# A change to a kernel

A Trainium2 kernel in Tile. Each change is traced through the code before it is run; then its result is given, and at the end why.

## The inputs

The reference program's inputs, by name, type and shape:

~~~text
x: float32 [8, 256, 256]
ctx_2048: float32 [8, 256, 512]
itok_Bx1_68_817: int32 [8, 1]
mask_BxS2_fk1: float32 [8, 256]
mask_BxS2_ik0: int32 [8, 256]
mask_BxS2_if0: int32 [8, 256]
L0_attn_wq_w: float32 [256, 256]
L0_attn_wk_w: float32 [256, 256]
L0_attn_wv_w: float32 [256, 256]
L0_attn_q_norm_w: float32 [256]
L0_attn_k_norm_w: float32 [256]
L0_attn_alpha_w: float32 [1, 16384]
L0_attn_theta_w: float32 [1, 16384]
L0_attn_eta_w: float32 [1, 16384]
L0_attn_mem_w0: float32 [512, 256]
L0_attn_mem_w1: float32 [256, 512]
L0_attn_mem_ln_w: float32 [256]
L0_xattn_W_src: float32 [512, 512]
L0_xattn_b_src: float32 [512]
L0_xattn_W_tgt: float32 [256, 256]
L0_xattn_b_tgt: float32 [256]
L0_xattn_W_out: float32 [256, 512]
L0_xattn_b_out: float32 [256]
L0_ffn_Wg: float32 [8, 256, 256]
L0_ffn_Wu: float32 [8, 256, 256]
L0_ffn_Wd: float32 [8, 256, 256]
L0_ffn_Wr: float32 [256, 8]
L0_ffn_temperature: float32 [1]
L1_attn_W_toP: float32 [256, 128]
L1_attn_W_U: float32 [256, 128, 4]
L1_attn_W_F: float32 [256, 128]
L1_attn_W_V: float32 [128, 4]
L1_attn_W_lam: float32 [128, 64]
L1_attn_B_mat: float32 [128, 64]
L1_attn_C_mat: float32 [64, 128]
L1_attn_W_fromP: float32 [128, 256]
L1_xattn_b: float32 [256]
L1_ffn_router_w: float32 [32, 256]
L1_ffn_router_bias: float32 [32]
L1_ffn_gate_w: float32 [32, 128, 256]
L1_ffn_up_w: float32 [32, 128, 256]
L1_ffn_down_w: float32 [32, 256, 128]
L1_ffn_sgate_w: float32 [512, 256]
L1_ffn_sup_w: float32 [512, 256]
L1_ffn_sdown_w: float32 [256, 512]
L2_attn_Wq: float32 [256, 256]
L2_attn_Wk: float32 [256, 256]
L2_attn_Wv: float32 [256, 256]
L2_attn_Wo: float32 [256, 256]
L2_attn_ln_w: float32 [256]
L2_attn_ln_b: float32 [256]
L2_xattn_b: float32 [1]
L2_ffn_w_gate: int32 [768, 256]
L2_ffn_w_up: int32 [768, 256]
L2_ffn_w_down: int32 [256, 768]
L3_attn_Wq: float32 [256, 256]
L3_attn_bq: float32 [256]
L3_attn_Wk: float32 [256, 256]
L3_attn_bk: float32 [256]
L3_attn_Wv: float32 [256, 256]
L3_attn_bv: float32 [256]
L3_attn_Wo: float32 [256, 256]
L3_attn_bo: float32 [256]
L3_attn_Wq_lsr: float32 [16, 16, 32]
L3_attn_Wk_lsr: float32 [16, 16, 32]
L3_xattn_W_in: float32 [256, 256]
L3_xattn_b_in: float32 [256]
L3_xattn_g_res: float32 [256]
L3_xattn_g_init: float32 [512]
L3_ffn_w1: float32 [256, 1024]
L3_ffn_b1: float32 [1024]
L3_ffn_w2: float32 [1024, 256]
L3_ffn_b2: float32 [256]
~~~

## The kernel

This version passes the check below. Parts that the changes do not touch are left out, as marked.

~~~python
import math
from contextlib import ExitStack
import numpy as np
import concourse.bass as bass
import concourse.tile as tile
from concourse import mybir
from concourse._compat import with_exitstack
from concourse.masks import make_identity
F32 = mybir.dt.float32
I32 = mybir.dt.int32
BF16 = mybir.dt.bfloat16
FP16 = mybir.dt.float16
# ... lines 13 to 17 left out
P = 128
B, S, D = 8, 256, 256
N = B * S
NT = N // P
# ... lines 22 to 31 left out
def k_of(ap, k):
    return ap.rearrange("p (k n) -> p k n", k=k)
# ... lines 34 to 47 left out
class Decoder:
    def __init__(self, ctx, tc, dram, out):
        self.tc, self.nc, self.dram, self.out = tc, tc.nc, dram, out
        nc = self.nc
        pool = lambda name, bufs, **kw: ctx.enter_context(tc.tile_pool(name=name, bufs=bufs, **kw))
        self.const = pool("const", 1)
        self.res = pool("res", 1)
        self.ring = pool("ring", RING)
        self.small = pool("small", 3)
# ... lines 57 to 63 stand in the diff
            nc.sync.dma_start(xb, dram["x"][b].rearrange("(h p) d -> p h d", p=P))
            self.x.append(xb)
        self.xn = self.res.tile([P, NT, D], F32, tag="xn", name="xn")
        self.xnT = self.res.tile([P, 2, N], F32, tag="xnT", name="xnT")
# ... lines 68 to 75 stand in the diff
        self.tri = self.const.tile([P, 3, P], BF16, tag="tri", name="tri")
        nc.gpsimd.tensor_copy(self.tri[:, 0, :], self.ident)
        nc.gpsimd.tensor_copy(self.tri[:, 1:3, :].rearrange("p a s -> p (a s)"), self.cst[:, C_CAUSAL : C_CAUSAL + S])
    def filled(self, name, shape, value):
        t = self.const.tile(shape, F32, tag=name, name=name)
        self.nc.vector.memset(t, value)
        return t
    def weights(self, src, dtype=F32):
        n = src.shape[1]
# ... lines 85 to 89 left out
    def row(self, name, pool, dtype=F32):
        shape = [P, self.dram[name].shape[1]]
        t = pool.tile(shape, dtype, tag=f"row_{name}", name=f"row_{name}", bufs=1)
        self.nc.scalar.dma_start(t, self.dram[name].to_broadcast(shape))
        return t
    def plain(self, name, pool):
        src = self.dram[name]
        t = pool.tile(list(src.shape), F32, tag=f"in_{name}", name=f"in_{name}", bufs=1)
        self.nc.scalar.dma_start(t, src)
        return t
    def banks(self, tc, name):
        ctx = ExitStack()
        pool = lambda n, bufs: ctx.enter_context(
            tc.tile_pool(name=f"{name}_{n}", bufs=bufs, space=PSUM, reuse_waits="tile")
        )
        heads = name in ("l0_xattn", "l1_xattn", "l2_xattn", "l3_attn")
# ... lines 106 to 110 left out
    def turned(self, *shape):
        flat = self.ps_t.tile([P, 512], F32, tag="tp", name="tp")[:, : math.prod(shape)]
        axes = " ".join("abc"[: len(shape)])
        sizes = dict(zip("abc", shape))
        return flat.rearrange(f"p ({axes}) -> p {axes}", **sizes)
    def bank(self, *shape):
        return self.ps_m.tile([P, *shape], F32, tag="mm", name="mm")
    def mm(self, out, *pairs):
        for i, (lhsT, rhs) in enumerate(pairs):
            self.pe(self.nc.tensor.matmul(out, lhsT=lhsT, rhs=rhs, start=i == 0, stop=i == len(pairs) - 1))
    def pe(self, ins):
# ... lines 122 to 128 stand in the diff
        if self.flip and self.pinned != "both":
            self.nc.vector.tensor_copy(dst, src)
        else:
            self.nc.scalar.copy(dst, src)
    def transposed(self, dst, srcs):
        for g in range(0, len(srcs), 4):
            part = srcs[g : g + 4]
            ps = self.ps_t.tile([P, 512], F32, tag="tp", name="tp")
# ... lines 137 to 178 stand in the diff
    def wides(self, pool, name, bufs, dh, ones=()):
        R = 32 if dh == 16 else 64
        out = []
        for i in range(bufs):
            t = pool.tile([P, 2, 512 // R, R], F32, tag=f"{name}{i}", name=f"{name}{i}", bufs=1)
            self.nc.gpsimd.memset(t, 0.0)
            for c in ones:
                self.nc.gpsimd.memset(t[:, :, :, c], 1.0)
            out.append(t)
        return out
    def groups(self, *parts):
        ps = self.turned(len(parts), S)
        for i, (dst, wide, g) in enumerate(parts):
# ... lines 192 to 196 left out
        for i, (dst, wide, g) in enumerate(parts):
            self.nc.scalar.copy(dst, ps[:, i, :])
    def attend(self, pool, nh, dh, prepare, finish, scale=1.0, causal=False):
        nc = self.nc
        R = 32 if dh == 16 else 64
        hp = P // R
        halves = hp == 4
# ... lines 204 to 207 left out
        at = lambda slot, fn: todo.setdefault(slot, []).append(fn)
        state, banks, ps, live_p, sums = {}, {}, {}, {}, {}
# ... lines 210 to 213 left out
        def masked(bank, cols, which):
            out = bank.rearrange("p (x s) -> p x s", s=P)[:, 0 : cols // P + 1 : cols // P, :]
            mask = self.tri[:, which : which + 1, :].to_broadcast([P, 2, P])
# ... lines 217 to 282 left out
        def divide(G):
# ... lines 284 to 290 left out
            for t in range(2):
                self.pe(nc.tensor.transpose(flat[:, t, :], oT[:, t * P : (t + 1) * P], self.ident))
            rden = self.small.tile([P, 2, hp], F32, tag="rden", name="rden")
            self.dve(nc.vector.reciprocal(rden, pt[:, :, :, dh]))
            self.dve(nc.vector.tensor_tensor(
                o[:, :, g * hp * dh : (g + 1) * hp * dh].rearrange("p t (h d) -> p t h d", d=dh),
                pt[:, :, :, :dh], rden.unsqueeze(3).to_broadcast([P, 2, hp, dh]), ALU.mult,
# ... lines 298 to 305 stand in the diff
                if 0 <= G < total // hp:
                    if i == 0:
                        qTs[G] = pool.tile([P, S], F32, tag="qT", name="qT", bufs=8)
                    parts.append((qTs[G], state[G * hp // nh][0], G % 4))
            if parts:
                self.groups(*parts)
        def ready(b, value):
            state[b] = value
        for b in range(B):
            for before, fn in prepare(b):
                at(b * nh - before, lambda b=b, fn=fn: ready(b, fn()))
        count = total // hp
        for G in range(-6, count + 6):
            def together(G=G):
                turn(G + 2, G - 1)
                if 0 <= G - 4 < count:
                    divide(G - 4)
                if 0 <= G - 3 < count:
# ... lines 324 to 330 stand in the diff
            m = n - lag
            if halves:
# ... lines 333 to 337 left out
            for fn in todo.pop(n, ()):
                fn()
            now[0] += 1
        self.pinned = False
# ... lines 342 to 346 left out
    def top_k(self, pool, s, e, k):
# ... lines 348 to 362 left out
        nc.vector.tensor_tensor(count, count, room.unsqueeze(2).to_broadcast([P, NT, e]), ALU.is_le)
# ... lines 364 to 366 left out
    def normalise(self, pool, w, least):
        nc = self.nc
        e = w.shape[2]
        total = pool.tile([P, NT], F32, tag="total", name="total")
        nc.vector.tensor_reduce(total, w, axis=AX.X, op=ALU.add)
# ... lines 372 to 381 stand in the diff
            if i == 0:
                accs[blk] = self.ps_a.tile([P, 4, D], F32, tag="acc", name="acc")
            acc = accs[blk]
            for t in range(4):
                self.pe(nc.tensor.matmul(
                    acc[:, t, :], lhsT=hT[:, t * P : (t + 1) * P], rhs=units[i][2],
                    start=i == 0 and t % 2 == 0, stop=i == len(units) - 1 and t % 2 == 1,
                ))
            if i < len(units) - 1:
                return
            if weight is None:
                for j in range(2):
                    self.add_to_x(2 * blk + j, None, acc[:, 2 * j : 2 * j + 2, :])
            else:
                for j in range(4):
# ... lines 397 to 403 stand in the diff
                self.mm(g, *[(gate[:, k, :], self.xnT[:, k, cols]) for k in range(2)])
                self.mm(u, *[(up[:, k, :], self.xnT[:, k, cols]) for k in range(2)])
                hT = pool.tile([P, 512], F32, tag="hT", name="hT", bufs=2)
                nc.scalar.activation(hT, g, AF.Silu)
                nc.vector.tensor_tensor(hT, hT, u, ALU.mult)
                if last:
                    narrow(*last)
                last = blk, i, hT
                yield
        narrow(*last)
        yield
    def l0_attn(self):
# ... lines 416 to 422 stand in the diff
            new = lambda tag, *shape: one.tile([P, *shape], F32, tag=tag, name=tag)
            twice = lambda tag, *shape: two.tile([P, *shape], F32, tag=tag, name=tag)
            small = lambda tag, *shape: few.tile([P, *shape], F32, tag=tag, name=tag)
            w0T, w1T, w1 = new("w0T", 2, 512), new("w1T", 4, D), new("w1", 2, 512)
            nc.scalar.dma_start(w0T, k_of(dram["l0a_w0T"], 2))
            nc.scalar.dma_start(w1T, k_of(dram["l0a_w1T"], 4))
            nc.scalar.dma_start(w1, k_of(dram["l0a_w1"], 2))
            ln = self.row("l0a_ln", one)
            qnw, knw = self.row("l0a_qnw", one), self.row("l0a_knw", one)
            s0, s1, sl = new("s0", 2, 512), new("s1", 4, D), new("sl", D)
            root, minus = new("root", 1), new("minus", 4)
# ... lines 434 to 443 left out
            def bank(*shape):
                flat = self.bank(512)[:, : math.prod(shape)]
                return flat.rearrange("p (a b) -> p a b", b=shape[1]) if len(shape) > 1 else flat
# ... lines 447 to 454 left out
            for n in range(B + 1):
                if n < B:
                    stats, mv, rstd = small("stats", 2, 6), small("fmv", 2, 2), small("frs", 2)
# ... lines 458 to 462 left out
                if n > 0:
                    b = n - 1
                    mv, rstd = mvs.pop(b)
# ... lines 466 to 470 left out
                    tp = bank(4, P)
# ... lines 472 to 486 left out
            def keys(c):
# ... lines 488 to 509 left out
                for k in range(2):
                    tp = bank(4, P)
# ... lines 512 to 555 left out
            scalar.activation(ab, ab, AF.Sigmoid, scale=1.0 / B)
            vector.tensor_scalar(beta, ab[:, 0], -1.0, 1.0, op0=ALU.mult, op1=ALU.add)
            eta = ab[:, 1]
            def queries(ts):
                for t in ts:
# ... lines 561 to 567 stand in the diff
                        yield
                for u in ts[::4]:
                    ss, rs = small("ss", 4), small("rs", 4)
                    for i in range(4):
                        scalar.activation(self.junk[:, :D], self.xn[:, u + i, :], AF.Square, accum_out=ss[:, i : i + 1])
                    inverse_root(rs, ss, 1.0 / D, 1e-6)
# ... lines 574 to 578 left out
                    for k in range(2):
                        tp = bank(4, P)
# ... lines 581 to 587 left out
            def chunk(c):
                at = lambda a: a[:, c // 2, c % 2 : c % 2 + 1]
# ... lines 590 to 593 left out
                ss, r, a, m, mb = (small(n, 4) for n in ("css", "cr", "ca", "cm", "cb"))
# ... lines 595 to 599 left out
                dw0 = [self.ps_t.tile([P, 512], F32, tag="tp", name="tp") for _ in range(2)]
# ... lines 601 to 603 left out
                def turn(i):
                    tp = bank(4, P)
                    for j in range(4):
                        tensor.transpose(tp[:, j, :], h[:, i, j * P : (j + 1) * P], self.ident)
                    hT[i] = twice("hT", 4, P)
                    scalar.copy(hT[i], tp)
# ... lines 610 to 712 left out
                for k in range(2):
                    tp = bank(4, P)
# ... lines 715 to 720 left out
            for c in range(4):
                train = chunk(c)
                for n in range(10):
# ... lines 724 to 728 left out
                    if c in (1, 2) and 4 <= n < 7:
                        next(made[c + 1])
                    if c == 3 and 4 <= n:
                        next(asked[0], None)
                next(train)
                fill = made[c + 2] if c < 2 else asked[c - 2]
                next(fill)
                next(train)
# ... lines 737 to 745 stand in the diff
                if j == 0:
                    hTs[blk] = new(("sg", "h")[blk % 2], 4, 512)
                scalar.activation(hTs[blk][:, j, :], ps, AF.Silu)
            def answer(blk, i):
                ps = self.ps_t.tile([P, 512], F32, tag="tp", name="tp")[:, :D]
                product(ps, *[(hTs[blk][:, j, i * P : (i + 1) * P], w1T[:, j, :]) for j in range(4)])
                ss, r = small("ass", 1), small("ar", 1)
# ... lines 753 to 780 stand in the diff
        bsrc, btgt, bout = (self.row(f"l0x_b{n}", pool) for n in ("src", "tgt", "out"))
        mcol = self.plain("l0x_mask", pool)
        gone = pool.tile([P, NT], F32, tag="gone", name="gone", bufs=1)
        nc.vector.tensor_scalar(gone, mcol, 0.0, -BIG, op0=ALU.is_equal, op1=ALU.mult)
        qs = self.wides(pool, "q", 3, 32, [32])
        ks = self.wides(pool, "k", 2, 32, [33])
# ... lines 787 to 799 stand in the diff
                kv = self.bank(512)
                cT = live["cT"]
                skv = pool.tile([P, 512], F32, tag="skv", name="skv")
                sq = pool.tile([P, D], F32, tag="sq", name="sq")
# ... lines 804 to 815 stand in the diff
                self.groups(*[(live["kT"][:, i, :], k, i) for i in (g, g + 1)])
                return q, live["kT"], v
            return [
                (11, load), (9, lambda: project(0)), (8, lambda: project(1)),
                (6, lambda: turn(0)), (4, lambda: turn(2)),
            ]
        def finish(b, o, later):
            xT = self.xnT[:, :, b * S : (b + 1) * S]
            oT = pool.tile([P, 2, S], F32, tag="oT", name="oT")
            def out():
                po = self.bank(2, D)
                for t in range(2):
                    ts = slice(t * P, (t + 1) * P)
                    self.mm(
                        po[:, t, :], *[(xT[:, k, ts], wout[:, k, :]) for k in range(2)],
                        *[(oT[:, k, ts], wout[:, 2 + k, :]) for k in range(2)],
                    )
                self.add_to_x(b, None, po)
            later(2, lambda: self.features(oT, o))
            later(3, out)
            return 4
        self.attend(pool, 8, 32, prepare, finish, 1.0 / math.sqrt(32))
# ... lines 838 to 844 stand in the diff
        lg = self.bank(NT, E)
        for t in range(NT):
            self.mm(lg[:, t, :], *[(self.xnT[:, k, t * P : (t + 1) * P], wr[:, k, :]) for k in range(2)])
        new = lambda tag: pool.tile([P, NT, E], F32, tag=tag, name=tag, bufs=1)
# ... lines 849 to 857 left out
        nc.scalar.activation(w, dist, AF.Exp, scale=-1.0 / 0.1)
        nc.scalar.activation(fb, dist, AF.Exp, scale=-1.0 / 0.3)
# ... lines 860 to 867 left out
        nc.vector.tensor_tensor(fb, fb, w, ALU.subtract)
# ... lines 869 to 871 left out
        for e in range(E):
            t = self.weights(dram["l0f_w"][e])
            gate, up, down = (k_of(t[:, 512 * i : 512 * (i + 1)], 2) for i in range(3))
            units = []
# ... lines 876 to 885 stand in the diff
        w2 = self.weights(dram["l1a_w2"])
        wlam, bmat, cmat, wfrom = w2[:, :64], w2[:, 64:128], w2[:, 128:256], w2[:, 256:512]
        wv = self.row("l1a_wv", pool).rearrange("p (n a) -> p n a", a=4)
# ... lines 889 to 893 left out
        for blk in range(4):
# ... lines 895 to 911 left out
            for j in range(2):
                js, cols = slice(64 * j, 64 * j + 64), slice(j * S, (j + 1) * S)
                pc = self.bank(S)
                self.mm(pc, (cmat[js, :], st[js, :]))
                nc.vector.tensor_tensor(tT[:, cols], tT[:, cols], pc, ALU.add)
            for j in range(2):
                po = self.bank(2, D)
# ... lines 919 to 929 stand in the diff
            def start():
                kT = pool.tile([P, 4, S], F32, tag="kT", name="kT", bufs=3)
                nc.sync.dma_start(kT, k_of(dram[f"ctxK{dh}"], 4)[:, :, b * S : (b + 1) * S])
                for j in range(P // R):
                    at = R * j + dh
                    nc.sync.dma_start(kT[at : at + 1], mask[b : b + 1].unsqueeze(1).to_broadcast([1, 4, S]))
                v = pool.tile([P, 2, 256 // dh, R], F32, tag="v", name="v", bufs=3)
                nc.sync.dma_start(v, dram[f"ctxV{dh}"][b].rearrange("(t p) (h r) -> p t h r", p=P, r=R))
                for t in range(2):
                    xt = self.x[b][:, t, :].rearrange("p (h d) -> p h d", d=dh)
                    c = slice(2 * b + t, 2 * b + t + 1)
                    nc.gpsimd.tensor_scalar(
                        q[:, t, :, :dh], xt, mv[:, 2 * b + t, 0:1], rstd[:, c], op0=ALU.subtract, op1=ALU.mult
                    )
                return q, kT, v
            return [(14 if dh == 16 else 7, start)]
        def finish(b, o, later):
            nc.gpsimd.tensor_tensor(self.x[b], self.x[b], o, ALU.add)
            return 3
        self.attend(pool, 256 // dh, dh, prepare, finish)
    def l1_xattn(self, pool):
        nc, dram = self.nc, self.dram
        bias = pool.tile([B, S], F32, tag="bias", name="bias", bufs=1)
        nc.scalar.dma_start(bias, dram["l1x_b"].to_broadcast([B, S]))
# ... lines 954 to 957 left out
        mask = pool.tile([B, S], F32, tag="mask", name="mask", bufs=1)
        nc.vector.tensor_scalar(
# ... lines 960 to 966 stand in the diff
        tiles = N * K // P + E
        hbm, keep = self.hbm, self.between
        xd = hbm.tile([N, D], F32, tag="xd", name="xd")
        yd = hbm.tile([tiles * P, D], F32, tag="yd", name="yd")
        wall = pool.tile([P, E * 768], F32, tag="wall", name="wall", bufs=1)
        shared = [self.weights(dram["l1f_s"][i]) for i in range(2)]
        place = keep.tile([P, NT * K], I32, tag="place", name="place")
# ... lines 974 to 980 stand in the diff
            )
        for c in range(8):
            cols = slice(c * 3072, (c + 1) * 3072)
            tc.keep_in_program_order(nc.sync.dma_start(wall[:, cols], dram["l1f_w"][:, cols]))
        units = []
        for t in shared:
            for j in range(2):
                at = lambda n: t[:, 768 * j + 256 * n : 768 * j + 256 * (n + 1)]
                units.append((k_of(at(0), 2), k_of(at(1), 2), at(2)))
        work = self.expert_steps(pool, units)
        with tc.tile_pool(name="l1f_route", bufs=1, reuse_waits="tile") as route:
            self.pinned = True
            steps = self.route(route, place, token, who, w4)
# ... lines 994 to 1002 left out
        for _ in work:
            pass
        self.results = yd, place, w4
    def expert_results(self, pool, b):
        _, vector, _, gpsimd = self.in_order
        yd, place, w4 = self.results
        K = w4.shape[2]
# ... lines 1010 to 1020 left out
    def gather(self, dst, src, rows, engine=None):
# ... lines 1022 to 1024 left out
    def route(self, pool, place, token, who, w4):
        nc, dram = self.nc, self.dram
        E, K, T = 32, 4, token.shape[1]
# ... lines 1028 to 1062 left out
        at = new("at", NT, E)
        nc.vector.tensor_tensor(at, num.rearrange("p e t -> p t e"), rank, ALU.add)
        nc.vector.scalar_tensor_tensor(at, at, 1.0, top, op0=ALU.add, op1=ALU.mult)
# ... lines 1066 to 1074 left out
        iota = self.cst[:, C_IOTA : C_IOTA + S]
# ... lines 1076 to 1122 left out
        def turn(i):
            xg = pool.tile([P, D], F32, tag="xg", name="xg", bufs=6)
            self.gather(xg, xd, token[:, i : i + 1])
            ps = self.turned(2, P)
            for k in range(2):
                self.pe(nc.tensor.transpose(ps[:, k, :], xg[:, k * P : (k + 1) * P], self.ident))
            xT = pool.tile([P, 2, P], F32, tag="xT", name="xT")
            nc.vector.tensor_copy(xT, ps)
            live[i] = xT
# ... lines 1132 to 1158 left out
        self.pinned = True
# ... lines 1160 to 1163 left out
        self.pinned = False
# ... lines 1165 to 1168 left out
        vector.tensor_reduce(s, blocks, axis=AX.X, op=ALU.max, apply_absolute_value=True)
# ... lines 1170 to 1172 left out
    def e4m3(self, pool, vector, scalar, dst, src):
# ... lines 1174 to 1184 left out
        vector.tensor_tensor(y, y, m, ALU.subtract)
        yield
        for j in range(nb):
            scalar.activation(dst[:, j, :], y[:, j, :], AF.Identity, scale=s[:, j : j + 1])
        yield
    def l2_attn(self, pool):
        nc, dram = self.nc, self.dram
        lnw, lnb = self.row("l2a_lnw", pool), self.row("l2a_lnb", pool)
# ... lines 1193 to 1202 stand in the diff
        rnd = self.slot()
        blocks = lambda a, i: a.rearrange("p (n i) -> p n i", i=P)[:, 4 * i : 4 * i + 4]
        for i in range(4):
            yield from self.e4m3(pool, vector, scalar, blocks(rnd, i), blocks(raw, i))
        r4 = rnd.rearrange("p (w o i) -> p w o i", w=4, o=2)
        for k in range(2):
            for w in range(0, 4, 2):
                tp = self.ps_t.tile([P, 512], F32, tag="tp", name="tp")
# ... lines 1211 to 1214 left out
    def rounded_attention(self, pool, b, wk, lnw, lnb, root):
        tensor, vector, scalar, gpsimd = self.in_order
        small = lambda tag, *shape: self.small.tile([P, *shape], F32, tag=tag, name=tag)
        new = lambda tag, bufs, *shape: pool.tile([P, *shape], F32, tag=tag, name=tag, bufs=bufs)
        def moments(src):
            stats, mv = small("fst", 2, 6), small("fmv", 2, 2)
            for t in range(2):
                vector.bn_stats(stats[:, t, :], src[:, t, :])
                vector.bn_aggr(mv[:, t, :], stats[:, t, :])
            return mv
        def inverse_root(mv):
            rstd = small("frs", 2)
# ... lines 1227 to 1229 left out
        def turned(src):
            tp = self.ps_t.tile([P, 4, P], F32, tag="tp", name="tp")
            for i, block in enumerate(src):
                tensor.transpose(tp[:, i, :], block, self.ident)
            return tp
# ... lines 1235 to 1241 left out
        mv = moments(self.x[b])
        yield
        rstd = inverse_root(mv)
# ... lines 1245 to 1252 left out
        mv = moments(xb)
        yield
        rstd = inverse_root(mv)
# ... lines 1256 to 1261 left out
        tp = turned(of(xb))
# ... lines 1263 to 1268 left out
        pqk, pv, a, q8, scale = {}, {}, {}, {}, {}
# ... lines 1270 to 1304 left out
        tp = turned([a[0][:, i // 2, i % 2, :] for i in range(4)])
# ... lines 1306 to 1309 left out
        tp = turned([a[1][:, i // 2, i % 2, :] for i in range(4)])
# ... lines 1311 to 1313 left out
        ps = self.bank(2, S)
# ... lines 1315 to 1318 left out
        vector.tensor_reduce(nm, ps, axis=AX.X, op=ALU.max)
# ... lines 1320 to 1327 left out
        tp = turned(of(p))
# ... lines 1329 to 1343 left out
        tp = turned(of(o))
        yield
        oT = new("oT", 2, 2, S)
        scalar.copy(flat(oT), tp.rearrange("p i s -> p (i s)"))
        yield
        po = self.bank(2, D)
        for t in range(2):
# ... lines 1351 to 1356 stand in the diff
        nc.scalar.dma_start(bias, dram["l2x_b"].to_broadcast([B, 1]))
        mi = pool.tile([B, S], I32, tag="mi", name="mi", bufs=1)
        nc.scalar.dma_start(mi, dram["mask_i"])
# ... lines 1360 to 1369 stand in the diff
            w = raw.bitcast(F32)
            nc.vector.tensor_scalar_mul(w[:, :1536], raw[:, :1536], 1.0 / 127.0)
            parts.append(w[:, :1536])
        gate, up, down = k_of(parts[0], 2), k_of(parts[1], 2), k_of(parts[2], 6)
        units = []
# ... lines 1375 to 1384 stand in the diff
        wk = k_of(self.weights(dram["l3a_wk"])[:, :1024], 2)
        lsr = self.plain("l3a_lsr", pool)
        bq, bkw = self.plain("l3a_bq", pool), self.plain("l3a_bkw", pool)
        bv, bo = self.row("l3a_bv", pool), self.row("l3a_bo", pool)
        bqv = pool.tile([P, 512], F32, tag="bqv", name="bqv", bufs=1)
        nc.gpsimd.tensor_copy(bqv[:, D:], bv)
        nc.vector.tensor_tensor(
            bkw, bkw, self.cst[:, C_ONE17 : C_ONE17 + 1].to_broadcast([P, 4]), ALU.add
# ... lines 1393 to 1400 left out
        heads = self.cst[:, C_HEADS : C_HEADS + P].unsqueeze(1).to_broadcast([P, 2, P])
# ... lines 1402 to 1411 left out
        two = lambda r: r.unsqueeze(1).to_broadcast([P, 2, D])
# ... lines 1413 to 1442 left out
        def finish(b, o, later):
            oT = pool.tile([P, 2, S], F32, tag="oT", name="oT")
            def out():
                po = self.bank(2, D)
                for t in range(2):
                    self.mm(po[:, t, :], *[(oT[:, k, t * P : (t + 1) * P], wo[:, k, :]) for k in range(2)])
                self.add_to_x(b, None, po)
            later(2, lambda: self.features(oT, o))
            later(4, out)
            return 6
        self.attend(pool, 16, 16, prepare, finish, 1.0 / math.sqrt(32.0), causal=True)
    def l3_xattn(self, pool):
        nc, dram = self.nc, self.dram
# ... lines 1456 to 1489 stand in the diff
        nc.vector.tensor_tensor_scan(end, one[:B, :], lf, -1.0, op0=ALU.mult, op1=ALU.add)
        nc.vector.tensor_scalar(lf, end, 0.0, float(S), op0=ALU.is_lt, op1=ALU.mult)
        nc.vector.tensor_tensor(end, end, lf, ALU.add)
        idx = pool.tile([P, 2, B], F32, tag="idx", name="idx", bufs=1)
        pi = self.bank(2, B)
        for k in range(2):
            nc.tensor.transpose(pi[:, k, :], end[:, k * P : (k + 1) * P], self.ident[:B, :B])
        nc.vector.tensor_copy(idx, pi)
        iota = self.cst[:, C_IOTA : C_IOTA + S]
        decay = k_of(self.cst[:, C_DECAY : C_DECAY + 2 * S], 2)
        for b in range(B):
# ... lines 1501 to 1519 stand in the diff
            nc.vector.tensor_scalar(plug, plug, 0.0, float(S - 1), op0=ALU.max, op1=ALU.min)
            for k in range(2):
                nc.vector.tensor_scalar(
                    hit[:, k, :], plug, self.cst[:, C_PIDX + k : C_PIDX + k + 1], None, op0=ALU.is_equal
                )
            po = self.bank(2, D)
            for t in range(2):
                ts = slice(t * P, (t + 1) * P)
# ... lines 1528 to 1543 stand in the diff
                ps = self.bank(512)
                self.mm(ps, *[(w1[:, k, i * P : (i + 1) * P], self.xnT[:, k, bass.ts(blk, 512)]) for k in range(2)])
                nc.scalar.activation(hT[:, i, :], ps, AF.Relu, bias=b1[:, i : i + 1])
            for j in range(2):
                po = self.bank(2, D)
                for t in range(2):
# ... lines 1550 to 1556 stand in the diff
        for b in range(B):
# ... lines 1558 to 1564 stand in the diff
            with tc.tile_pool(name="l1f_hbm", bufs=1, space=bass.MemoryType.DRAM) as self.hbm:
                self.layers(self.l1_ffn, self.l2_attn)
        self.layers(self.l2_xattn, self.l2_ffn, self.l3_attn, self.l3_xattn, self.l3_ffn)
        self.store()
# ... lines 1569 to 1574 stand in the diff
                    layer(pool)
@with_exitstack
def decoder_kernel(ctx: ExitStack, tc: tile.TileContext, dram, out):
    Decoder(ctx, tc, dram, out).run()
# ... lines 1579 to 1600 left out
def laid_out(i):
    cat = lambda *parts: np.concatenate(parts, axis=1)
    T = lambda a: np.swapaxes(a, -1, -2)
    ctx = i["ctx_2048"]
    ctxT = ctx.reshape(N, 512).T
    kw, vw = {}, {}
    for dh, R in ((16, 32), (32, 64)):
# ... lines 1608 to 1625 left out
    both = lambda g, u: np.concatenate([T(g).reshape(-1, 2, P, g.shape[-2]), T(u).reshape(-1, 2, P, g.shape[-2])], axis=3)
# ... lines 1627 to 1703 left out
    dram = {
        k[3:]: nc.dram_tensor(k, a.shape, mybir.dt.from_np(a.dtype), kind="ExternalInput").ap()
        for k, a in arrays.items()
    }
# ... lines 1708 to 1712 left out
~~~

## The check

Each version is built for the chip and then run in the instruction-level simulator with its race detector on. The run must end, and the outputs must be finite and agree with the reference within bounds. A version can fail by a data race, a semaphore race, a deadlock, NaN or inf, wrong values, a read of memory that it has not written, or a refusal by the build. The simulator fills memory that was never written with NaN and refuses most reads of bytes that still belong to an earlier tile. Tile gives a tile its slot at its first write; tiles of one tag take their slots in the order in which the code first writes them, while other ready work may be reordered; a deadlock over slots is found when the kernel is built. The race detector takes semaphore waits and drains, with what follows from them, as order. Queue order serves between TensorE's matmuls and transposes, except in the row-tile case below; on another engine it does not order a compute instruction's write after an earlier compute instruction's read, whatever the distance. It also counts as data races, when nothing orders them, two engines on one PSUM bank and 32-partition quadrant, reads included; two matmuls from different row tiles of one tiling mode into one bank and quadrant; and two Pool instructions in which different Q7 cores both read or both write the same 16 partitions, the cores being counted from each operand's start partition. A wait on an engine's compute instruction covers its earlier compute instructions. Most reads of SBUF or PSUM bytes last written under another tensor's name are refused, padding included.

## Change 1, to the kernel above

~~~diff
--- before.py
+++ after.py
@@ -57,7 +57,7 @@
         self.in_order = [InOrder(tc, e) for e in (nc.tensor, nc.vector, nc.scalar, nc.gpsimd)]
         self.flip = 0
         self.side = "left"
-        self.pinned, self.measured = False, None
+        self.pinned, self.next, self.ready = False, None, None
         self.x = []
         for b in range(B):
             xb = self.res.tile([P, 2, D], F32, tag=f"x{b}", name=f"x{b}")
@@ -68,8 +68,8 @@
         self.ident = self.const.tile([P, P], F32, tag="ident", name="ident")
         make_identity(nc, self.ident)
         self.ones = self.filled("ones", [P, P], 1.0)
+        self.minus = self.filled("minus", [P, 2], -0.5)
         self.eps5 = self.filled("eps5", [P, 1], 1e-5)
-        self.eps6 = self.filled("eps6", [P, 1], 1e-6)
         self.junk = self.const.tile([P, 512], F32, tag="junk", name="junk")
         self.cst = self.const.tile([P, C_END], F32, tag="cst", name="cst")
         nc.scalar.dma_start(self.cst, dram["consts"])
@@ -122,7 +122,7 @@
         if self.pinned:
             self.tc.keep_in_program_order(ins)
     def dve(self, ins):
-        if self.pinned == "both":
+        if self.pinned in ("both", "all"):
             self.tc.keep_in_program_order(ins)
     def evac(self, dst, src):
         self.flip ^= 1
@@ -137,42 +137,47 @@
             for i, src in enumerate(part):
                 self.pe(self.nc.tensor.transpose(ps[:, i * P : (i + 1) * P], src, self.ident))
             self.evac(dst[:, g * P : (g + len(part)) * P], ps[:, : len(part) * P])
-    def rsqrt(self, dst, src, scale, eps):
-        self.nc.scalar.activation(dst, src, AF.Sqrt, bias=eps, scale=scale)
-        self.nc.vector.reciprocal(dst, dst)
     def tile_of(self, t):
         return self.x[t // 2][:, t % 2, :]
-    def measure(self, b, h):
-        stats = self.small.tile([P, 6], F32, tag="stats", name="stats")
-        self.dve(self.nc.vector.bn_stats(stats, self.x[b][:, h, :]))
-        self.dve(self.nc.vector.bn_aggr(self.measured[:, 2 * b + h, :], stats))
-    def moments(self):
-        if self.measured is None:
-            self.measured = self.small.tile([P, NT, 2], F32, tag="mv", name="mv", bufs=2)
-            for b in range(B):
-                for h in range(2):
-                    self.measure(b, h)
-        mv, self.measured = self.measured, None
-        rstd = self.small.tile([P, NT], F32, tag="rstd", name="rstd", bufs=1)
-        self.rsqrt(rstd, mv[:, :, 1], 1.0, self.eps5)
-        return mv, rstd
-    def centred(self, dst, src, mv, rstd, t):
-        self.nc.vector.tensor_scalar(
-            dst, src, mv[:, t, 0:1], rstd[:, t : t + 1], op0=ALU.subtract, op1=ALU.mult
-        )
-    def norm(self, transpose=True):
-        mv, rstd = self.moments()
-        for t in range(NT):
-            self.centred(self.xn[:, t, :], self.tile_of(t), mv, rstd, t)
-        if transpose:
-            self.transpose_xn()
-    def transpose_xn(self):
-        for k in range(2):
-            for g in range(4):
-                self.transposed(
-                    self.xnT[:, k, g * 512 : (g + 1) * 512],
-                    [self.xn[:, 4 * g + i, k * P : (k + 1) * P] for i in range(4)],
+    def engines(self):
+        nc, ordered = self.nc, {"all": 4, "both": 2, True: 1, False: 0}[self.pinned]
+        free = nc.tensor, nc.vector, nc.scalar, nc.gpsimd
+        return (*self.in_order[:ordered], *free[ordered:])
+    def follow(self, kind):
+        self.ready, self.next = self.next, None
+        if kind:
+            mv = self.small.tile([P, NT, 2], F32, tag="mv", name="mv", bufs=2)
+            self.next = kind, mv, self.small.tile([P, NT], F32, tag="rstd", name="rstd", bufs=2)
+    def following(self, b, bank=None):
+        if not self.next:
+            return []
+        (scale, eps, whole), mv, rstd = self.next
+        ts = slice(2 * b, 2 * b + 2)
+        def measure(h):
+            _, vector, _, _ = self.engines()
+            stats = self.small.tile([P, 6], F32, tag="stats", name="stats")
+            vector.bn_stats(stats, self.x[b][:, h, :])
+            vector.bn_aggr(mv[:, 2 * b + h, :], stats)
+        def root():
+            _, _, _, gpsimd = self.engines()
+            gpsimd.tensor_scalar(rstd[:, ts], mv[:, ts, 1], scale, eps, op0=ALU.mult, op1=ALU.add)
+            gpsimd.tensor_tensor(rstd[:, ts], rstd[:, ts], self.minus, ALU.pow)
+        def centre():
+            _, vector, _, _ = self.engines()
+            for t in range(2 * b, 2 * b + 2):
+                vector.tensor_scalar(
+                    self.xn[:, t, :], self.tile_of(t), mv[:, t, 0:1], rstd[:, t : t + 1],
+                    op0=ALU.subtract, op1=ALU.mult,
                 )
+        def turn():
+            tensor, _, scalar, _ = self.engines()
+            tp = bank(4, P) if bank else self.turned(4, P)
+            for i in range(4):
+                k, t = i // 2, i % 2
+                tensor.transpose(tp[:, i, :], self.xn[:, 2 * b + t, k * P : (k + 1) * P], self.ident)
+            scalar.copy(self.xnT[:, :, b * S : (b + 1) * S], tp.rearrange("p (k t) s -> p k (t s)", k=2))
+        steps = [lambda: measure(0), lambda: measure(1), root]
+        return steps + [centre, turn] if whole else steps
     def add_to_x(self, b, h, value):
         xt = self.x[b] if h is None else self.x[b][:, h, :]
         self.dve(self.nc.vector.tensor_tensor(xt, xt, value, ALU.add))
@@ -298,8 +303,8 @@
             ))
             if g == 3:
                 done = finish(b, sums.pop(("o", b)), lambda wait, fn: at(now[0] + wait, fn))
-                for t in range(2):
-                    at(now[0] + done + 2 * t, lambda t=t: self.measure(b, t))
+                for wait, fn in zip((0, 2, 3, 6, 8) if halves else (0, 1, 1, 3, 4), self.following(b)):
+                    at(now[0] + done + wait, fn)
         def turn(*Gs):
             parts = []
             for i, G in enumerate(Gs):
@@ -324,7 +329,6 @@
                     blend(G - 3)
             at(G * hp + hp - 1, together)
         self.pinned = "both"
-        self.measured = self.small.tile([P, NT, 2], F32, tag="mv", name="mv", bufs=2)
         now = [min(todo)]
         while todo or now[0] <= total + lag + 1:
             n = now[0]
@@ -372,10 +376,10 @@
         nc.vector.tensor_scalar_max(total, total, least)
         nc.vector.reciprocal(total, total)
         nc.vector.tensor_tensor(w, w, total.unsqueeze(2).to_broadcast([P, NT, e]), ALU.mult)
-    def experts(self, pool, units, weight=None):
-        for _ in self.expert_steps(pool, units, weight):
+    def experts(self, pool, units, weight=None, final=False):
+        for _ in self.expert_steps(pool, units, weight, final):
             pass
-    def expert_steps(self, pool, units, weight=None, blocks=range(4)):
+    def expert_steps(self, pool, units, weight=None, final=False):
         nc = self.nc
         accs, last = {}, None
         def narrow(blk, i, hT):
@@ -397,7 +401,11 @@
                     t = 4 * blk + j
                     xt = self.tile_of(t)
                     nc.vector.scalar_tensor_tensor(xt, acc[:, j, :], weight[:, t, :], xt, op0=ALU.mult, op1=ALU.add)
-        for blk in blocks:
+            if final:
+                for b in (2 * blk, 2 * blk + 1):
+                    for step in self.following(b):
+                        step()
+        for blk in range(4):
             cols = bass.ts(blk, 512)
             for i, (gate, up, _) in enumerate(units):
                 g, u = self.bank(512), self.bank(512)
@@ -416,7 +424,8 @@
         nc, tc, dram = self.nc, self.tc, self.dram
         tensor, vector, scalar, gpsimd = self.in_order
         pool = lambda n: tc.tile_pool(name=f"l0a{n}", bufs=n, reuse_waits="tile")
-        with pool(1) as one, pool(2) as two, pool(3) as few:
+        with pool(1) as one, pool(3) as few, ExitStack() as training:
+            two = training.enter_context(pool(2))
             w = self.weights(dram["l0a_w"])
             wq, wkv = k_of(w[:, :512], 2), k_of(w[:, 512:1536], 2)
             gates = k_of(self.weights(dram["l0a_gates"])[:, :384], 2)
@@ -561,7 +570,7 @@
                     q = self.xn[:, t, :]
                     ps = bank(D)
                     product(ps, *[(self.xnT[:, k, t * P : (t + 1) * P], wq[:, k, :]) for k in range(2)])
-                    sgq = twice("sgq", D)
+                    sgq = few.tile([P, D], F32, tag="sgq", name="sgq", bufs=2)
                     scalar.activation(sgq, ps, AF.Sigmoid)
                     vector.tensor_tensor(q, sgq, ps, ALU.mult)
                     if t % 2 == 1:
@@ -737,9 +746,9 @@
                 for n in range(3):
                     next(fill)
                 left = train
-            self.pinned = "both"
-            self.measured = self.small.tile([P, NT, 2], F32, tag="mv", name="mv", bufs=2)
-            hTs = {}
+            training.close()
+            self.pinned = "all"
+            hTs, steps, later = {}, {}, {}
             def ask(blk, j):
                 ps = bank(512)
                 product(ps, *[(w0T[:, k, j * P : (j + 1) * P], self.xnT[:, k, blk * 512 : (blk + 1) * 512]) for k in range(2)])
@@ -753,28 +762,35 @@
                 scalar.activation(self.junk[:, :D], ps, AF.Square, accum_out=ss)
                 inverse_root(r, ss, 1.0 / D, 1e-6)
                 return ps, r
-            def add(t, ps, r):
-                u = twice("u", D)
+            def add(n, t, ps, r):
+                u = few.tile([P, D], F32, tag="sgq", name="sgq", bufs=2)
                 vector.scalar_tensor_tensor(u, ps, r, ln, op0=ALU.mult, op1=ALU.mult)
                 xt = self.tile_of(t)
                 vector.tensor_tensor(xt, xt, u, ALU.add)
-                self.measure(t // 2, t % 2)
+                if t % 2 == 0:
+                    steps[t // 2] = self.following(t // 2, bank)
+                for step in steps[t // 2][t % 2 : 1 + 2 * (t % 2)]:
+                    step()
+                if t % 2 == 1:
+                    for wait, step in enumerate(steps[t // 2][3:]):
+                        later[n + 1 + wait] = step
             waiting = []
-            for blk in range(5):
+            for blk in range(6):
                 for j in range(4):
+                    n = 4 * blk + j
                     if blk < 4:
                         ask(blk, j)
                     if blk < 2:
                         next(asked[1], None)
-                    if blk > 0:
-                        waiting.append((4 * (blk - 1) + j, *answer(blk - 1, j)))
-                    if len(waiting) > 1:
-                        add(*waiting.pop(0))
-            add(*waiting.pop(0))
+                    if 0 < blk < 5:
+                        waiting.append((n - 4, *answer(blk - 1, j)))
+                    if n in later:
+                        later.pop(n)()
+                    if len(waiting) > (blk < 5):
+                        add(n, *waiting.pop(0))
             self.pinned = False
     def l0_xattn(self, pool):
         nc, dram = self.nc, self.dram
-        self.norm()
         wsrc = k_of(self.weights(dram["l0x_wsrc"]), 4)
         w = self.weights(dram["l0x_w"])
         wtgt, wout = k_of(w[:, :512], 2), k_of(w[:, 512:1536], 4)
@@ -787,13 +803,14 @@
         vs = self.wides(pool, "v", 3, 32, [32])
         two = lambda a: a.unsqueeze(1).to_broadcast([P, 2, a.shape[1]])
         heads = lambda a: a.rearrange("p (h d) -> p h d", d=32)
+        gpsimd = self.in_order[3]
         def prepare(b):
             q, k, v = qs[b % 3], ks[b % 2], vs[b % 3]
             live = {}
             def load():
                 live["cT"] = cT = pool.tile([P, 4, S], F32, tag="cT", name="cT")
-                nc.gpsimd.dma_start(cT, k_of(dram["ctxT"], 4)[:, :, b * S : (b + 1) * S])
-                nc.gpsimd.tensor_tensor(self.x[b], self.x[b], two(bout), ALU.add)
+                nc.sync.dma_start(cT, k_of(dram["ctxT"], 4)[:, :, b * S : (b + 1) * S])
+                gpsimd.tensor_tensor(self.x[b], self.x[b], two(bout), ALU.add)
             def project(t):
                 m = slice(2 * b + t, 2 * b + t + 1)
                 at = b * S + t * P
@@ -804,12 +821,12 @@
                 self.mm(kv, *[(cT[:, i, t * P : (t + 1) * P], wsrc[:, i, :]) for i in range(4)])
                 self.dve(nc.vector.tensor_tensor(skv, kv, bsrc, ALU.add))
                 for dst, src in ((k, skv[:, :D]), (v, skv[:, D:])):
-                    nc.gpsimd.tensor_scalar_mul(dst[:, t, :, :32], heads(src), mcol[:, m])
-                nc.gpsimd.tensor_copy(k[:, t, :, 32], gone[:, m].to_broadcast([P, 8]))
+                    gpsimd.tensor_scalar_mul(dst[:, t, :, :32], heads(src), mcol[:, m])
+                gpsimd.tensor_copy(k[:, t, :, 32], gone[:, m].to_broadcast([P, 8]))
                 pq = self.bank(D)
                 self.mm(pq, *[(self.xnT[:, i, at : at + P], wtgt[:, i, :]) for i in range(2)])
                 self.dve(nc.vector.tensor_tensor(sq, pq, btgt, ALU.add))
-                nc.gpsimd.tensor_scalar_mul(q[:, t, :, :32], heads(sq), mcol[:, m])
+                gpsimd.tensor_scalar_mul(q[:, t, :, :32], heads(sq), mcol[:, m])
             def turn(g):
                 if g == 0:
                     live["kT"] = pool.tile([P, 4, S], F32, tag="kT", name="kT", bufs=3)
@@ -838,7 +855,6 @@
     def l0_ffn(self, pool):
         nc, dram = self.nc, self.dram
         E = 8
-        self.norm()
         wr = k_of(self.plain("l0f_wr", pool), 2)
         temp = self.row("l0f_temp", pool)
         nc.vector.reciprocal(temp, temp)
@@ -876,10 +892,9 @@
             for i in range(2):
                 cols = slice(i * P, (i + 1) * P)
                 units.append((gate[:, :, cols], up[:, :, cols], down[:, i, :]))
-            self.experts(pool, units, w[:, :, e : e + 1])
+            self.experts(pool, units, w[:, :, e : e + 1], final=e == E - 1)
     def l1_attn(self, pool):
         nc, dram = self.nc, self.dram
-        self.norm()
         w = self.weights(dram["l1a_w"])
         wp, wf = k_of(w[:, :256], 2), k_of(w[:, 256:512], 2)
         wu = w[:, 512:1536].rearrange("p (k n a) -> p k n a", k=2, a=4)
@@ -919,11 +934,12 @@
                 for t in range(2):
                     self.mm(po[:, t, :], (tT[:, j * S + t * P : j * S + (t + 1) * P], wfrom))
                 self.add_to_x(2 * blk + j, None, po)
-    def memory(self, pool, dh, mask, scale):
+                for step in self.following(2 * blk + j):
+                    step()
+    def memory(self, pool, dh, mask):
         nc, dram = self.nc, self.dram
         R = 32 if dh == 16 else 64
-        mv, rstd = self.moments()
-        nc.vector.tensor_scalar_mul(rstd, rstd, scale)
+        _, mv, rstd = self.ready
         qs = self.wides(pool, "q", 3, dh, [dh])
         def prepare(b):
             q = qs[b % 3]
@@ -960,7 +976,7 @@
             mask, self.cst[:B, C_IOTA : C_IOTA + S], lens, -1.0e12, op0=ALU.is_ge, op1=ALU.mult
         )
         nc.vector.tensor_tensor(mask, mask, bias, ALU.add)
-        self.memory(pool, 16, mask, 0.25)
+        self.memory(pool, 16, mask)
     def l1_ffn(self, pool):
         nc, tc, dram = self.nc, self.tc, self.dram
         E, K = 32, 4
@@ -974,7 +990,6 @@
         token = pool.tile([P, tiles], I32, tag="token", name="token", bufs=1)
         who = pool.tile([1, P], I32, tag="who", name="who", bufs=1)
         w4 = keep.tile([P, NT, K], F32, tag="w4", name="w4")
-        self.norm()
         for b in range(B):
             nc.sync.dma_start(
                 xd[b * S : (b + 1) * S].rearrange("(h p) d -> p h d", p=P), self.xn[:, 2 * b : 2 * b + 2, :]
@@ -1193,10 +1208,12 @@
         root = pool.tile([P, 2], F32, tag="root", name="root", bufs=1)
         nc.gpsimd.memset(root, -0.5)
         wT = self.slot()
+        self.pinned = "all"
         staggered(
             (0, self.rounded_weights(pool, wT)),
             *((10 * b, self.rounded_attention(pool, b, k_of(wT, 2), lnw, lnb, root)) for b in range(B)),
         )
+        self.pinned = False
     def rounded_weights(self, pool, wT):
         tensor, vector, scalar, _ = self.in_order
         raw = self.weights(self.dram["l2a_w"])
@@ -1351,6 +1368,9 @@
             product(po[:, t, :], *[(oT[:, k, half(t)], wk[:, k, 768:]) for k in range(2)])
         yield
         vector.tensor_tensor(self.x[b], self.x[b], po, ALU.add)
+        for step in self.following(b):
+            step()
+            yield
     def l2_xattn(self, pool):
         nc, dram = self.nc, self.dram
         bias = pool.tile([B, 1], F32, tag="bias", name="bias", bufs=1)
@@ -1360,10 +1380,9 @@
         mask = pool.tile([B, S], F32, tag="mask", name="mask", bufs=1)
         nc.vector.tensor_scalar(mask, mi, 1.0, BIG, op0=ALU.subtract, op1=ALU.mult)
         nc.vector.tensor_scalar(mask, mask, bias, None, op0=ALU.add)
-        self.memory(pool, 32, mask, 32.0**-0.5)
+        self.memory(pool, 32, mask)
     def l2_ffn(self, pool):
         nc, dram = self.nc, self.dram
-        self.norm()
         parts = []
         for i in range(3):
             raw = self.weights(dram["l2f_w"][i], I32)
@@ -1375,10 +1394,9 @@
         for i in range(6):
             cols = slice(i * P, (i + 1) * P)
             units.append((gate[:, :, cols], up[:, :, cols], down[:, i, :]))
-        self.experts(pool, units)
+        self.experts(pool, units, final=True)
     def l3_attn(self, pool):
         nc, dram = self.nc, self.dram
-        self.norm()
         w = self.weights(dram["l3a_w"])
         wq, wo = k_of(w[:, :512], 2), k_of(w[:, 512:1024], 2)
         wqv = k_of(w[:, 1024:2048], 2)
@@ -1456,34 +1474,31 @@
         ctx_sb = []
         for b in range(B):
             c = pool.tile([P, 2, 512], F32, tag=f"ctx{b}", name=f"ctx{b}", bufs=1)
-            nc.gpsimd.dma_start(c, dram["ctx"][b].rearrange("(h p) d -> p h d", p=P))
+            nc.sync.dma_start(c, dram["ctx"][b].rearrange("(h p) d -> p h d", p=P))
             ctx_sb.append(c)
-        self.norm(transpose=False)
         w = self.weights(dram["l3x_w"])
         win = k_of(w[:, :512], 2)
         gcol = self.plain("l3x_gcol", pool)
         for k in range(2):
             nc.vector.tensor_scalar_mul(win[:, k, :], win[:, k, :], gcol[:, k : k + 1])
-        brow = self.plain("l3x_brow", pool)
+        brow = self.row("l3x_brow", pool)
         logp = np.float32(-0.001)
         dt = np.float32(-np.log(-np.expm1(logp)))
         ginit = self.row("l3x_ginit", pool)
         nc.vector.tensor_scalar(
             ginit, ginit, float(np.float32(1.0) / dt), float(dt * np.exp(logp)), op0=ALU.mult, op1=ALU.mult
         )
-        ss = pool.tile([P, 2, NT], F32, tag="ss", name="ss", bufs=1)
+        ss = pool.tile([P, NT], F32, tag="ss", name="ss", bufs=1)
         for t in range(NT):
-            nc.scalar.activation(self.junk[:, :D], self.xn[:, t, :], AF.Square, accum_out=ss[:, 0, t : t + 1])
-            nc.scalar.activation(self.junk, ctx_sb[t // 2][:, t % 2, :], AF.Square, accum_out=ss[:, 1, t : t + 1])
-        self.rsqrt(ss[:, 0, :], ss[:, 0, :], 1.0 / D, self.eps5)
-        self.rsqrt(ss[:, 1, :], ss[:, 1, :], 1.0 / 512, self.eps5)
-        for t in range(NT):
-            nc.vector.tensor_scalar_mul(self.xn[:, t, :], self.xn[:, t, :], ss[:, 0, t : t + 1])
-        self.transpose_xn()
+            nc.scalar.activation(self.junk, ctx_sb[t // 2][:, t % 2, :], AF.Square, accum_out=ss[:, t : t + 1])
+        nc.scalar.activation(ss, ss, AF.Sqrt, bias=self.eps5, scale=1.0 / 512)
+        nc.vector.reciprocal(ss, ss)
         li = pool.tile([B, S], I32, tag="li", name="li", bufs=1)
         nc.scalar.dma_start(li, dram["patch_lens"])
         lf = pool.tile([B, S], F32, tag="lf", name="lf", bufs=1)
         end = pool.tile([B, S], F32, tag="end", name="end", bufs=1)
+        ones16 = pool.tile([P, P], FP16, tag="ones16", name="ones16", bufs=1)
+        nc.vector.memset(ones16, 1.0)
         one = pool.tile([P, S], F32, tag="one", name="one", bufs=1)
         nc.vector.memset(one, 1.0)
         nc.vector.tensor_copy(lf, li)
@@ -1501,19 +1516,20 @@
             u = pool.tile([P, 2, D], F32, tag="u", name="u")
             for t in range(2):
                 nc.vector.scalar_tensor_tensor(
-                    u[:, t, :], ctx_sb[b][:, t, :D], ss[:, 1, 2 * b + t : 2 * b + t + 1], ginit,
+                    u[:, t, :], ctx_sb[b][:, t, :D], ss[:, 2 * b + t : 2 * b + t + 1], ginit,
                     op0=ALU.mult, op1=ALU.mult,
                 )
             pd = self.bank(2, D)
             for t in range(2):
                 self.mm(pd[:, t, :], *[(decay[:, s, t * P : (t + 1) * P], u[:, s, :]) for s in range(t + 1)])
             dep = pool.tile([P, 2, D], F32, tag="dep", name="dep")
-            self.evac(dep, pd)
+            nc.vector.tensor_tensor(dep, pd, brow.unsqueeze(1).to_broadcast([P, 2, D]), ALU.add)
             hit = pool.tile([P, 2, S], F32, tag="hit", name="hit")
+            ends = pool.tile([P, 2, S], FP16, tag="ends", name="ends")
             for k in range(2):
-                nc.vector.tensor_scalar(hit[:, k, :], iota, idx[:, k, b : b + 1], None, op0=ALU.is_equal)
+                nc.vector.tensor_scalar(ends[:, k, :], iota, idx[:, k, b : b + 1], None, op0=ALU.is_equal)
             pc = self.bank(S)
-            self.mm(pc, *[(self.ones, hit[:, k, :]) for k in range(2)])
+            self.mm(pc, *[(ones16, ends[:, k, :]) for k in range(2)])
             plug = pool.tile([P, S], F32, tag="plug", name="plug")
             nc.vector.tensor_scalar_min(plug, pc, 1.0)
             nc.vector.tensor_tensor_scan(plug, one, plug, -1.0, op0=ALU.mult, op1=ALU.add)
@@ -1528,16 +1544,19 @@
                 at = b * S + t * P
                 self.mm(
                     po[:, t, :], *[(self.xnT[:, k, at : at + P], win[:, k, :]) for k in range(2)],
-                    *[(hit[:, k, ts], dep[:, k, :]) for k in range(2)], (self.ones[:1, :], brow),
+                    *[(hit[:, k, ts], dep[:, k, :]) for k in range(2)],
                 )
             self.add_to_x(b, None, po)
+            for step in self.following(b):
+                step()
     def l3_ffn(self, pool):
         nc, dram = self.nc, self.dram
-        self.norm()
         w1 = k_of(self.weights(dram["l3f_w1"]), 2)
         w2 = k_of(self.weights(dram["l3f_w2"]), 8)
         b1 = self.plain("l3f_b1", pool)
-        b2 = self.plain("l3f_b2", pool)
+        b2 = self.row("l3f_b2", pool)
+        for b in range(B):
+            nc.gpsimd.tensor_tensor(self.x[b], self.x[b], b2.unsqueeze(1).to_broadcast([P, 2, D]), ALU.add)
         for blk in range(4):
             hT = pool.tile([P, 8, 512], F32, tag="fh", name="fh")
             for i in range(8):
@@ -1550,7 +1569,6 @@
                     c = (2 * j + t) * P
                     self.mm(
                         po[:, t, :], *[(hT[:, i, c : c + P], w2[:, i, :]) for i in range(8)],
-                        (self.ones[:1, :], b2),
                     )
                 self.add_to_x(2 * blk + j, None, po)
     def store(self):
@@ -1558,7 +1576,14 @@
             self.nc.sync.dma_start(self.out[b].rearrange("(h p) d -> p h d", p=P), self.x[b])
     def run(self):
         tc = self.tc
+        plain, twice = (1.0, 1e-5, True), (1.0 + 1e-5, 1e-10, True)
+        asking = lambda dh: (float(dh), dh * 1e-5, False)
+        self.follows = {
+            "l0_attn": plain, "l0_xattn": plain, "l0_ffn": plain, "l1_attn": asking(16), "l1_xattn": plain,
+            "l2_attn": asking(32), "l2_xattn": plain, "l2_ffn": plain, "l3_attn": twice, "l3_xattn": plain,
+        }
         with self.banks(tc, "l0_attn"):
+            self.follow(plain)
             self.l0_attn()
         self.layers(self.l0_xattn, self.l0_ffn, self.l1_attn, self.l1_xattn)
         with tc.tile_pool(name="between", bufs=1, reuse_waits="tile") as self.between:
@@ -1569,6 +1594,7 @@
     def layers(self, *layers):
         for layer in layers:
             name = layer.__name__
+            self.follow(self.follows.get(name))
             with self.banks(self.tc, name):
                 self.side = "right" if self.side == "left" else "left"
                 with self.tc.tile_pool(name=name, bufs=2, side=self.side, reuse_waits="tile") as pool:
~~~

### Trace

**Step 1. Inventory.**
- Init: `measured` becomes `next, ready`. `eps6` goes and `minus` [P,2] = -0.5 arrives in `const`.
- `dve`: also pins under `"all"`.
- `norm`, `moments`, `rsqrt`, `transpose_xn` go. `engines`, `follow`, `following` come. Tags are `mv` (bufs 2), `rstd` (bufs 1 to 2) and `stats` in `small`, `tp` or `mm` in PSUM, plus `xn` and `xnT`.
- `attend`: the steps go into slots.
- `expert_steps`: `final` replaces `blocks`.
- `l0_attn`: pool `two` closes early; `sgq` and `u` move to `few`, bufs 2; new schedule `later`, six blocks.
- `l0_xattn`: Pool pinned, `cT` loaded from SP.
- `l0_ffn`, `l1_attn`, `memory`, `l1_ffn`, `l2_attn`, `l2_ffn`, `l3_attn`: their norms are replaced.
- `l3_xattn`: SP loads, `brow` as a row, `ss` [P,16], FP16 `ones16` and `ends`.
- `l3_ffn`: bias added to `x` on Pool.
- `run`, `layers`: calls of `follow`.

**Step 2. Does each consumer get its own statistics?** `self.follow(plain)` precedes `l0_attn`. `layers` then runs `self.ready, self.next = self.next, None` per layer. `l1_attn` makes `asking(16)`; `l1_xattn` moves it to `ready`, and `memory` reads `_, mv, rstd = self.ready`. `l2_attn` makes `asking(32)` for `l2_xattn` likewise. `l1_ffn` and `l3_ffn` get None and `following` returns `[]`. Every other layer has the kind that its successor needs: all three of `l1_ffn`, `l2_ffn`, `l3_ffn` are preceded by `plain`, and `l3_xattn` by `twice`. The map matches the removed calls.

**Step 3. The arithmetic.** For dh = 16 the root is (16·var + 16e-5)^-0.5, which is 0.25·(var + 1e-5)^-0.5, the old scale. dh = 32 gives 32^-0.5 likewise. For `twice`, with n² = var/(var+e), the product of the two old roots is 1/sqrt(var + e·var + e²); the tuple (1 + 1e-5, 1e-10) is that. The Pool operands are SBUF [P,2] tiles starting at partition 0, so each core keeps its own 16 partitions. `minus` is written by `filled` before any use. The write of `rstd` and its read by the pow are both Pool; Tile tracks that dependency.

**Step 4. Slots of `mv` and `rstd`.** First writes fall in layer order, one tile a layer. In `l1_xattn` the ready tile (fourth) and the next tile (fifth) live together; the fifth needs the third's slot, whose last readers are the `centre` steps of `l0_ffn`, earlier in the code. Two slots suffice.

**Step 5. `l0_attn` schedule.** At n = 4 `waiting` holds t = 0. At n = 5 t = 1 is appended and `add(5, 0)` runs `steps[0:1]`, one measure. At n = 6 `add(6, 1)` runs `steps[1:3]`, the second measure and the root, and sets `later[7]`, `later[8]`. At n = 8 t = 3 sets 9 and 10, so keys never collide. In the middle, n = 12 adds t = 7 and sets 13 and 14. At n = 19 t = 15 is appended and t = 14 added. At n = 20 `blk < 5` is False, so `len(waiting) > 0` adds t = 15 and sets 21 and 22. The loop reaches 23, so all steps run.

Can `turn` overwrite queries that `ask` still needs? Batch 0 columns 0:256 are rewritten at n = 8, while `ask(0, ·)` read them at n = 0 to 3. Batch 7 is rewritten at n = 22, after the reads at n = 12 to 15. The remaining `asked[1]` work touches the second half, before blocks 2 and 3 ask.

**Step 6. Closing `two`.** Is a tile of it used afterwards? `hTs` takes tags `sg` and `h` from `one`; `w0T` and `w1T` are in `one`; `sgq` and `u` now share one tag in `few`, both [P,256] F32 and consumed within their caller. `train` is not advanced after the loop. The printed part of `queries` uses `few` only; its lines 574 to 578 and 581 to 587 are left out. `two` is the last pool entered, so the close is last-in first-out.

**Step 7. PSUM in `following`.** In `l0_attn` `bank(4, P)` is one 2 KiB bank, filled by four transposes and emptied by one pinned `scalar.copy`. Elsewhere `self.turned(4, P)` has 512 fp32 values, also one bank. With i = 2k + t, the view `p (k t) s -> p k (t s)` matches the [P,2,256] destination. PE, which writes only PSUM, and ACT, which reads it, are legal here, and Tile serialises two engines on one bank. No bank that `turn` takes is held across steps.

**Step 8. `attend`.** In `l0_xattn` `out` runs 3 slots after `finish`, reading `xnT` of batch b and adding to `x[b]`; `done` = 4. Waits are 0, 1, 1, 3, 4, so `turn` comes at 8, after that read. In `l3_attn` `out` is at 4, `done` 6, waits up to 8. In `memory` the add is inside `finish` and measures start at 3. All targets exceed the current slot, and `while todo` drains the last batch. Under `"both"`, `engines` pins PE and DVE and leaves ACT and Pool free; the tile dependencies still order root after measure and centre after root.

**Step 9. `l0_xattn` Pool order.** `gpsimd` is now pinned in `load` and `project`. Each such instruction waits on DMA, DVE or PE work issued earlier in the code, so pinned queues share one order and form no cycle. `cT` from SP is a plain F32 load with no cast. The bias add to `x[b]` does not change the norm, since `xn` was centred in `l0_attn`.

**Step 10. Experts.** With `final`, `narrow` for block 0 is called after the gate and up products of block 1, unit 0. It rewrites `xnT` columns 0:512, which the last expert has finished reading in code order. Block 3 ends with `narrow(*last)` after the loop. `l0_ffn` sets `final` only for e = 7, so earlier experts see the old `xnT`.

**Step 11. `l2_attn` and `l1_attn`.** `whole` is False, so three steps only, after the final add to `x[b]`. `"all"` gives four pinned engines, as that code already uses. `l1_ffn` reads `xn` by DMA; `centre` wrote all 16 tiles in `l1_xattn`.

**Step 12. `l3_xattn`.** `brow` is now added to `dep`. Is it counted exactly once per output? `plug` is clamped to 0..255 and compared with `C_PIDX` over both k, so each column of `hit` has a single 1: the sum is `dep` of one row plus `brow`. `ends` and `ones16` are both FP16, holding 0 and 1, and the product accumulates in fp32, so counts are exact. `dep` takes one PSUM input and one SBUF input, which DVE allows. `hit` is now first written after `plug`, before its only read.

**Step 13. `l3_ffn`.** The Pool add of `b2` follows the measure and centre reads of `x[b]` in code, so Tile orders it, and `xnT` is unaffected. Neither operand is in PSUM.

**Step 14. Weighing.** No printed line gives a race, a cycle, an unwritten read or a wrong value. The riskiest new access is the early rewrite of `xnT` by `turn`; in `l0_attn` `later[n + 1 + wait] = step` places it after the block's `ask`, and in `attend` `now[0] + done + wait` places it after `out`. Remaining doubt lies in left-out lines that might name `two`, `eps6` or `rsqrt`, and in slots of the pinned queues. The forecast is a pass.

Verdict before the run: it passes the check (chance of passing: 80 in 100).

### Result

The version passed the check. It also gave the right result on a Trainium2 chip.

## Why change 1 passed

A near version read memory that it had not written, or went out of bounds:

~~~text
RuntimeError: Attempt to read data for sbuf tensor mv_114 (id: 23) accessed memory that's partially uninitialized
~~~

From that version to this one:

~~~diff
--- before.py
+++ after.py
@@ -770,5 +770,5 @@
                 if t % 2 == 0:
                     steps[t // 2] = self.following(t // 2, bank)
-                for step in steps[t // 2][2 * (t % 2) : 1 + 2 * (t % 2)]:
+                for step in steps[t // 2][t % 2 : 1 + 2 * (t % 2)]:
                     step()
                 if t % 2 == 1:
~~~

The easiest place to break is the hand-split step list in `l0_attn`. `following` returns `steps = [lambda: measure(0), lambda: measure(1), root]`, then `centre` and `turn`. `add` must run the first three over the two tiles of a batch, and it takes them with `steps[t // 2][t % 2 : 1 + 2 * (t % 2)]`: `[0:1]` for an even t, `[1:3]` for an odd one. `steps[t // 2][3:]` then goes into `later`. All five run once, in order.

The near version sliced `2 * (t % 2) : 1 + 2 * (t % 2)`, which is `[0:1]` and `[2:3]`. `measure(1)` never ran, so `vector.bn_aggr(mv[:, 2 * b + h, :], stats)` left entry 2b + 1 unwritten. `root` reads both entries through `mv[:, ts, 1]` with `ts = slice(2 * b, 2 * b + 2)`. That fits "sbuf tensor mv_114 ... partially uninitialized". The message names the tensor but not the instruction; the first reader is likely that Pool `tensor_scalar` for b = 0.

The rule comes from the check and the message: most reads of memory that was never written are refused. The near version on a chip: not run.

The trace in hindsight. The forecast was right. Step 5 decided it: "At n = 6 `add(6, 1)` runs `steps[1:3]`, the second measure and the root" includes the second measure, which the near version lost; it kept the root. Recounted, the even and odd slices cover 0, then 1 and 2, and the rest go to n = 7 and 8; the last batch ends at 21 and 22, inside 24 trips. Step 1 is false on one point that did not matter: `l2_attn` had no norm replaced; the diff only adds `self.pinned = "all"` and the `following` steps there. Steps 5 and 6 rested partly on left-out lines, for `asked[1]`, for `train` and for uses of `two`. The result settles those for this build, and the doubts over `eps6`, `rsqrt` and the slots of the pinned queues.

To carry over. When a change cuts one list of steps into slices spread over loop trips, write out the indices that each trip runs and check that every step which writes a buffer runs before the step that reads the whole of it.
